# A change to a kernel

A Trainium2 kernel in raw Bass. Each change is traced through the code before it is run; then its result is given, and at the end why.

## The inputs

The reference program's inputs, by name, type and shape:

~~~text
x: float32 [4096, 128]
adj: float32 [4096, 4096]
L0_gnn_d_list: float32 [3, 4096]
L0_gnn_weight: float32 [128, 128]
L0_gnn_filt: float32 [3, 4096]
L0_gnn_bias: float32 [128]
L1_gnn_t: float32 [1]
L1_gnn_alpha: float32 [1]
L1_gnn_W: float32 [128, 128]
L1_gnn_b: float32 [128]
L2_gnn_W1: float32 [128, 128]
L2_gnn_b1: float32 [128]
L2_gnn_W2: float32 [128, 128]
L2_gnn_b2: float32 [128]
L3_gnn_W: float32 [128, 256]
L3_gnn_b: float32 [128]
~~~

## The kernel

This version passes the check below. Parts that the changes do not touch are left out, as marked.

~~~python
from contextlib import ExitStack
import concourse.bass as bass
from concourse import mybir
F32 = mybir.dt.float32
F16 = mybir.dt.float16
BF16 = mybir.dt.bfloat16
U32 = mybir.dt.uint32
ALU = mybir.AluOpType
ACT = mybir.ActivationFunctionType
AXX = mybir.AxisListType.X
P = 128
CHUNK = 512
TPC = CHUNK // P
KEPT = 7
UNIT = 5
STORES = [(0, 3), (3, 5)]
LAG = 4
ROW_PIECES = 2
X_PARTS = 4
TOP = 4
WIDE = 4
WIDE5 = 6
# ... lines 23 to 38 stand in the diff
Y_SCALE = {-1: 256.0, 0: 16.0, 1: 128.0, 2: 512.0, 3: 512.0, 4: 128.0}
OPERAND = [0, 1, 0, 1, 1, 0]
def gnn_kernel(nc, x, adj, d_list, w0, filt, bias0, alpha, w1, b1, wz, bz, w2, b2, w3, b3, out):
    N, D = x.shape
    JD = d_list.shape[0]
    KT = N // P
    NCH = N // CHUNK
    NAT_UNITS = KT // TPC
    XT_PART = KT // X_PARTS
    UPC = (KT - KEPT) // UNIT
    assert D == P and UPC * UNIT + KEPT == KT and NCH % 2 == 0
    at_dram = nc.dram_tensor("at_scratch", [NCH, UPC, P, UNIT * 2 * CHUNK], F16).ap()
    x_dram = [None, nc.dram_tensor("x1_scratch", [N, D], F32).ap(), nc.dram_tensor("x2_scratch", [N, D], F32).ap(),
              nc.dram_tensor("x3_scratch", [N, D], F32).ap()]
    x_dram[0] = x
    y_dram = nc.dram_tensor("y_scratch", [N, D], F32).ap()
    part_dram = nc.dram_tensor("part_scratch", [NCH, P, CHUNK], F32).ap()
    with ExitStack() as ctx:
# ... lines 57 to 62 left out
        kept = sb("kept", [P, NCH, KEPT, 2, CHUNK], F16)
        slot_elems = UNIT * 2 * CHUNK
        nat_elems = TPC * CHUNK * 2
# ... lines 66 to 74 left out
        near = [region[:, near_end - (s + 1) * 2 * N:near_end - s * 2 * N].bitcast(F32) for s in range(2)]
        tile_elems = 2 * CHUNK
# ... lines 77 to 86 left out
        zT = yop[0][:, :, :, :].rearrange("p h t f -> p h (t f)")
# ... lines 88 to 90 left out
        hT = sb("hT", [P, CHUNK], F32)
        xT = sb("xT", [P, CHUNK], F32)
# ... lines 93 to 96 left out
        gath_all = sb("gath_all", [P, TPC, TOP, D], F32)
        gath = [gath_all[:, t, :, :] for t in range(TPC)]
        sqT = gath_all[:, :, :, :].rearrange("p t r f -> p (t r f)").bitcast(BF16)
# ... lines 100 to 107 left out
        ident16 = wT[:, 0, 0:D // 2].bitcast(BF16)
        bias = {k: sb(f"bias{k}", [P, D], F32) for k in (1, 2, 3)}
        bias[4], bias[5] = bias[2], bias[1]
        alpha_c = sb("alpha_c", [P, 1], F32)
        alpha_acc = sb("alpha_acc", [P, 1], F32)
        one_alpha = sb("one_alpha", [P, 1], F32)
        eps_ln = sb("eps_ln", [P, 1], F32)
        eps_d2 = sb("eps_d2", [P, 1], F32)
        scale = sb("scale", [P, KT], F32)
        rs_part = [sb(f"rs_part{b}", [P, NAT_UNITS, TPC], F32) for b in range(2)]
        rs = sb("rs", [P, KT], F32)
        inv_deg = sb("inv_deg", [P, KT], F32)
        zero_deg = rs_part[1][:, :, :].rearrange("p u t -> p (u t)")
        dinv = sb("dinv", [P, KT], F32)
        dinv2 = inv_deg
        droot = dinv
        stats = sb("stats", [P, TPC, 6], F32)
        mv = sb("mv", [P, TPC, 2], F32)
        std = sb("std", [P, TPC], F32)
# ... lines 127 to 133 stand in the diff
        idx_homes = [wz_sb[:, :], wT[:, 0, :]]
        idx_tiles = D // 8
        S = bias[3][:, :].rearrange("p (t r) -> p t r", r=TOP)
        def idx8(i):
            return idx_homes[i // idx_tiles].bitcast(U32).rearrange("p (t r) -> p t r", r=8)[:, i % idx_tiles, :]
        dinv2y = scale
        acc = [ps(f"acc{b}", [P, CHUNK]) for b in range(2)]
        pt = [ps(f"pt{b}", [P, CHUNK]) for b in range(4)]
        pnat = ps("pnat", [P, TPC, D])
# ... lines 143 to 149 stand in the diff
        util_nat = pt[3][:, :].rearrange("p (t f) -> p t f", t=TPC)
        wide5 = wide + [pt[0][:, :], pt[1][:, :]]
        def late_acc(p, c):
            if p == 4:
                return wide[c] if c < WIDE else pt[c % 2][:, :]
            return wide5[c] if c < len(wide5) else wide[c - len(wide5)]
        par_loaded, late_loaded, consts, ident_made = [sem(f"par_loaded{q}") for q in range(2)], sem("late_loaded"), sem("consts"), sem("ident_made")
        x0_loaded = [sem(f"x0_loaded{q}") for q in range(X_PARTS)]
        y0_ready = sem("y0_ready")
        setup_pe, setup_dve = sem("setup_pe"), sem("setup_dve")
        nat_loaded = [sem(f"nat_loaded{s}") for s in range(4)]
        rows_summed_act, rows_summed_dve = sem("rows_summed_act"), sem("rows_summed_dve")
        tr_done, high_done, low_done = sem("tr_done"), sem("high_done"), sem("low_done")
        stage_used = sem("stage_used")
        stage_stored = [[sem(f"stage_stored{s}_{part}") for part in range(len(STORES))] for s in range(2)]
        unit_loaded = [sem(f"unit_loaded{s}") for s in range(UPC)]
        unit_used = sem("unit_used")
        acc_full, hT_ready, nat_full, nat_read = sem("acc_full"), sem("hT_ready"), sem("nat_full"), sem("nat_read")
        xT_full, xT_ready, zT_read = sem("xT_full"), sem("xT_ready"), sem("zT_read")
# ... lines 169 to 176 left out
        sq_ready, sqT_full, sqT_ready = sem("sq_ready"), sem("sqT_full"), sem("sqT_ready")
        near_full, near_copied, near_used = sem("near_full"), sem("near_copied"), sem("near_used")
        d2_ready, S_ready, deg_ready, root_ready = sem("d2_ready"), sem("S_ready"), sem("deg_ready"), sem("root_ready")
        dinv_ready, yhi_ready, yw_full, yw_ready = sem("dinv_ready"), sem("yhi_ready"), sem("yw_full"), sem("yw_ready")
# ... lines 181 to 190 left out
        def nth(passes, p, c):
            return passes.index(p) * NCH + c + 1
        ALL = [0, 1, 2, 3, 4, 5]
        XT = [2, 3, 4, 5]
        XTS = [2, 4, 5]
# ... lines 196 to 206 left out
        LATE = ([(4, c, u) for c in range(WIDE, NCH) for u in range(UPC)]
# ... lines 208 to 227 left out
        def rows(t, c):
            return t[bass.ds(c * CHUNK, CHUNK), :].rearrange("(t p) f -> p t f", p=P)
        def per_row(v, c):
            return v[:, bass.ds(c * TPC, TPC)].unsqueeze(2).to_broadcast([P, TPC, D])
        def over_tiles(v):
            return v[:, :].unsqueeze(1).to_broadcast([P, TPC, D])
# ... lines 234 to 242 left out
        def _(sp):
            def load_natural(c, par, m):
                for u in range(NAT_UNITS):
# ... lines 246 to 253 left out
                    sp.dma_start(nat[s], adj[bass.ds(c * CHUNK, CHUNK), u * CHUNK:(u + 1) * CHUNK]
                                 .rearrange("(t p) k -> p t k", p=P)).then_inc(nat_loaded[s], 16)
                    if first(c) and u < X_PARTS:
                        q = slice(u * XT_PART, (u + 1) * XT_PART)
# ... lines 258 to 273 left out
            for k, (c, u, k0) in enumerate(UNITS1):
# ... lines 275 to 282 left out
                sp.dma_start(ring[u][:, k0:, :, :].rearrange("p k h n -> p (k h n)"),
                             at_dram[c, u, :, k0 * 2 * CHUNK:]).then_inc(unit_loaded[u], 16)
            def stream(p):
                def units(c, par, m):
                    for u in range(UPC):
                        if u == UPC - 1:
                            sp.wait_ge(acc_full, p * NCH + c)
                        elif p == 2 and first(c):
                            sp.wait_ge(unit_used, used1(UNITS1.index(units1(u)[-1])))
                        else:
                            sp.wait_ge(unit_used, used1(len(UNITS1)) + ((p - 2) * NCH + c - 1) * (UPC - 1) + u + 1)
                        sp.dma_start(ring[u].rearrange("p k h n -> p (k h n)"),
                                     at_dram[bass.ds(c, 1), u, :, :].rearrange("c p n -> (c p) n")
# ... lines 296 to 307 left out
            for kt in range(KEPT, KT):
                u, k = divmod(kt - KEPT, UNIT)
                for c in range(WIDE):
                    n = (kt - KEPT) * WIDE + c
                    if n == REGION_TILES:
                        sp.wait_ge(zT_read, NCH)
                    if n >= TILE_SLOTS:
                        sp.wait_ge(tile_used, n - TILE_SLOTS + 1)
                    sp.dma_start(tiles[n % TILE_SLOTS].rearrange("p h n -> p (h n)"),
                                 at_dram[c, u, :, k * 2 * CHUNK:(k + 1) * 2 * CHUNK]
                                 ).then_inc(tile_loaded[n % TILE_SLOTS], 16)
                if kt in LATE_AT:
                    sp.wait_ge(near_used, KT - 1 if LATE_AT[kt] == 0 else KT)
                    load_late(LATE_AT[kt])
            sp.wait_ge(acc_full, nth(ALL, 4, WIDE - 1))
            sp.wait_ge(yop_ready, nth(YOP, "y", NCH - 1))
            sp.wait_ge(xT_full, nth(XT, 4, NCH - 1))
            for b in range(2):
                sp.wait_ge(y_stored[b], 16 * NCH // 2)
            for k in range(len(LATE_AT), len(LATE)):
                load_late(k)
# ... lines 329 to 340 stand in the diff
                pool.dma_start(dst, src).then_inc(par_loaded[1], 16)
            def store_units(c, par, m):
                for u in range(UPC):
                    s = (par * UPC + u) % 2
                    for part, (k0, k1) in enumerate(STORES):
                        pool.wait_ge(low_done, c * KT + KEPT + u * UNIT + k1)
                        pool.nop(nofuse=True)
                        cols = slice(k0 * 2 * CHUNK, k1 * 2 * CHUNK)
                        pool.dma_start(at_dram[bass.ds(c, 1), u, :, cols].rearrange("c p n -> (c p) n"),
                                       stage_flat[s][:, cols]).then_inc(stage_stored[s][part], 16)
            each_chunk(pool, store_units)
            def load_xin(p, source, c, first):
                if not first:
                    pool.wait_ge(xin_free, nth(XIN, p, c) - 1)
                pool.nop(nofuse=True)
                pool.dma_start(xin[:, :, :], rows(source, c)).then_inc(xin_loaded, 16)
# ... lines 357 to 360 left out
            for c in range(NCH):
# ... lines 362 to 365 left out
                if c >= 2:
                    pool.dma_start(xT[:, :], part_dram[c, :, :]).then_inc(part_loaded, 16)
# ... lines 368 to 379 left out
            def step(ins):
                steps[0] = steps[0] + 1
                ins.then_inc(chain_pool, 1)
                pool.wait_ge(chain_pool, steps[0])
            def distances(g_tiles, g):
                pool.wait_ge(near_used, (g + 1) * TPC)
                step(nc.gpsimd.tensor_scalar(S[:, g_tiles, :], top8[:, g_tiles, 0:TOP], -2.0 / (Z_SCALE * Z_SCALE), None,
                                             ALU.mult))
                step(nc.gpsimd.tensor_tensor(S[:, g_tiles, :], S[:, g_tiles, :],
                                             sq[:, g_tiles].unsqueeze(2).to_broadcast([P, TPC, TOP]), ALU.add))
                nc.gpsimd.tensor_scalar(S[:, g_tiles, :], S[:, g_tiles, :], 0.0, None, ALU.max).then_inc(d2_ready, 1)
            def degree_sums(g_tiles, g):
                pool.wait_ge(S_ready, 2 * g + 2)
                step(nc.gpsimd.tensor_tensor(droot[:, g_tiles], rs[:, g_tiles], S[:, g_tiles, 0], ALU.add))
                for r in range(1, TOP):
                    last = nc.gpsimd.tensor_tensor(droot[:, g_tiles], droot[:, g_tiles], S[:, g_tiles, r], ALU.add)
                    if r < TOP - 1:
                        step(last)
                last.then_inc(deg_ready, 1)
            def scales(g_tiles, g):
                pool.wait_ge(dinv_ready, g + 1)
                nc.gpsimd.tensor_tensor(S[:, g_tiles, :], S[:, g_tiles, :], dinv2[:, g_tiles].unsqueeze(2)
                                        .to_broadcast([P, TPC, TOP]), ALU.mult).then_inc(S_scaled, 1)
            def low_y(g_tiles, g):
# ... lines 404 to 409 left out
                step(last)
                nc.gpsimd.tensor_tensor(yop[1][:, 1, g_tiles, :], x2, yop[1][:, 0, g_tiles, :], ALU.subtract
                                        ).then_inc(yop_ready, 1)
            for g in range(NCH):
                for stage_of in (distances, degree_sums, scales, low_y):
                    stage_of(slice(g * TPC, (g + 1) * TPC), g)
                pool.wait_ge(yw_ready, g + 1)
# ... lines 417 to 421 left out
            pool.wait_ge(near_full, KT * NCH)
# ... lines 423 to 428 left out
            for c in range(NCH):
                for t in range(TPC):
                    if c > 0:
                        pool.wait_ge(gath_used, (c - 1) * TPC + t + 1)
                    for r in range(TOP):
                        pool.indirect_dma_start(gath[t][:, r, :], None, y_dram,
                                                bass.IndirectOffsetOnAxis(ap=idx8(c * TPC + t)[:, r:r + 1], axis=0)
# ... lines 436 to 442 left out
        def act_epilogue(act, p, c, par):
            n = nth(ALL, p, c)
            if p in (2, 5):
# ... lines 446 to 450 left out
                nc.scalar.activation(xT[:, :], turned[:, :], ACT.Copy,
                                     scale=one_alpha[:, 0:1] if p == 2 else 1.0).then_inc(xT_ready, 1)
            if p in (0, 3, 4, 5) or (p == 1 and isinstance(c, int) and c < 2):
                act.wait_ge(acc_full, n)
                if not (p == 0 and isinstance(c, int) and c == 0):
                    act.wait_ge(nat_full, n - 1)
                nc.scalar.activation(hT[:, :], late_acc(p, c) if p >= 4 else acc[par][:, :], ACT.Copy,
                                     scale=1.0 / (A_SCALE * Y_SCALE[p - 1])).then_inc(hT_ready, 1)
            if p in (1, 2, 5):
                act_finish(act, p, c)
        def act_finish(act, p, c):
            act.wait_ge(var_ready, nth(XIN, p, c))
            nc.scalar.activation(std[:, :], mv[:, :, 1], ACT.Sqrt, bias=eps_ln[:, 0:1]).then_inc(std_ready, 1)
            target = {1: x_dram[1], 2: x_dram[2], 4: x_dram[3], 5: out}[p]
            act.wait_ge(xout_ready, nth(XIN, p, c))
            act.nop(nofuse=True)
            act.dma_start(rows(target, c), xout[:, :, :]).then_inc(xout_stored, 16)
        @block.scalar
# ... lines 469 to 475 stand in the diff
                    act.wait_ge(tr_done, g + 1)
                    if kt < KEPT:
                        dst = kept[:, bass.ds(c, 1), kt, 0, :].rearrange("p c n -> p (c n)")
                    else:
                        u = (kt - KEPT) // UNIT
                        s = (par * UPC + u) % 2
                        if (kt - KEPT) % UNIT == 0 and not (isinstance(c, int) and c * UPC + u < 2):
                            if u == 1:
                                act.wait_ge(acc_full, c)
                            else:
                                act.wait_ge(stage_used, c * (UPC - 1) + u - 1 if u > 1 else c * (UPC - 1))
                        for part, (k0, k1) in enumerate(STORES):
                            if (kt - KEPT) % UNIT == k0 and not (isinstance(c, int) and c * UPC + u < 2):
                                act.wait_ge(stage_stored[s][part], 16 * (m * UPC + (par * UPC + u) // 2))
                        dst = stage[s][:, (kt - KEPT) % UNIT, 0, :]
                    nc.scalar.activation(dst, pt[kt % 4][:, :], ACT.Copy, scale=A_SCALE).then_inc(high_done, 1)
                    if kt % 2 == 1:
                        u, t = divmod(kt, TPC)
# ... lines 494 to 501 left out
                        nc.scalar.activation(discard[:, 0:CHUNK], nat[u % 4][:, t, :], ACT.Copy,
                                             accum_out=rs_part[par][:, u, t:t + 1]).then_inc(rows_summed_act, 1)
                    if kt == 7 and not first(c):
                        act_epilogue(act, 0, c - 1, 1 - par)
                    if kt == KT - 2 and not (isinstance(c, int) and c < 2):
                        act.wait_ge(part_full, c - 1)
                        if not isinstance(c, int) or c > 2:
                            act.wait_ge(part_stored, 16 * (c - 2))
                        nc.scalar.activation(xT[:, :], pxT[:, :], ACT.Copy, scale=1.0 / (A_SCALE * Y_SCALE[0])
                                             ).then_inc(part_ready, 1)
                        act.wait_ge(part_ready, c - 1)
                        act.dma_start(part_dram[bass.ds(c, 1), :, :].rearrange("c p n -> (c p) n"), xT[:, :]
                                      ).then_inc(part_stored, 16)
            each_chunk(act, split_high, 4)
            act_epilogue(act, 0, NCH - 1, 1)
            act.wait_ge(deg_ready, 1)
            nc.scalar.activation(droot[:, :], rs[:, :], ACT.Sqrt).then_inc(root_ready, 1)
            for p in (1, 2):
# ... lines 520 to 534 stand in the diff
            with act.Fori(2, NCH // 2 - 1) as pair:
                third(pair * 2, 0, pair)
                third(pair * 2 + 1, 1, pair)
            third(NCH - 2, 0, NCH // 2 - 1)
            act_epilogue(act, 3, NCH - 1, 1)
            copy_near(0, range(FIRST_NEAR))
            copy_squares(NCH - 1, 1)
            copy_near(0, range(FIRST_NEAR, NCH))
            def weights(g):
                tiles_g = slice(g * TPC, (g + 1) * TPC)
                act.wait_ge(d2_ready, g + 1)
                nc.scalar.activation(S[:, tiles_g, :], S[:, tiles_g, :], ACT.Sqrt, bias=eps_d2[:, 0:1]).then_inc(S_ready, 1)
                act.wait_ge(S_ready, 2 * g + 1)
                nc.scalar.activation(S[:, tiles_g, :], S[:, tiles_g, :], ACT.Exp, scale=-0.5).then_inc(S_ready, 1)
            def degrees(g):
                tiles_g = slice(g * TPC, (g + 1) * TPC)
                act.wait_ge(deg_ready, g + 2)
                nc.scalar.activation(droot[:, tiles_g], droot[:, tiles_g], ACT.Sqrt).then_inc(root_ready, 1)
            def turned_x2(g):
# ... lines 554 to 556 left out
                nc.scalar.activation(xT[:, :], late_turn[:, :], ACT.Copy).then_inc(xT_ready, 1)
            def high_y(g):
                act.wait_ge(dinv_ready, g + 1)
                act.wait_ge(x2_loaded[g % 2], 16 * (g // 2 + 1))
                for t in range(TPC):
                    kt = g * TPC + t
                    last = nc.scalar.activation(yop[1][:, 0, kt, :], x2_in[g % 2][:, t, :], ACT.Copy,
                                                scale=dinv2y[:, kt:kt + 1])
                last.then_inc(yhi_ready, 1)
            def scale_yw(g):
                act.wait_ge(yw_full, g + 1)
                if g >= 2:
                    act.wait_ge(y_stored[g % 2], 16 * (g // 2))
                for t in range(TPC):
                    kt = g * TPC + t
                    last = nc.scalar.activation(yw[g % 2][:, t, :], util_nat[:, t, :], ACT.Copy,
                                                scale=dinv2[:, kt:kt + 1])
                last.then_inc(yw_ready, 1)
            for i in range(KT + TPC + 1):
# ... lines 576 to 582 stand in the diff
                        turned_x2(g)
                        weights(g)
                    elif step_of == 1:
                        degrees(g)
                    elif step_of == 2:
                        high_y(g)
                    else:
                        scale_yw(g)
            act.wait_ge(xT_ready, nth(XTS, 4, NCH - 1))
            for c in range(SUMS_AHEAD):
                act_epilogue(act, 4, c, None)
            for c in range(NCH):
                act_finish(act, 4, c)
                if c + SUMS_AHEAD < NCH:
                    act_epilogue(act, 4, c + SUMS_AHEAD, None)
            for c in range(NCH):
                act_epilogue(act, 5, c, None)
            act.wait_ge(xout_stored, 16 * nth(XIN, 5, NCH - 1))
        @block.vector
        def _(dve):
            count = [0]
            def step(ins):
                count[0] = count[0] + 1
                ins.then_inc(chain_dve, 1)
                dve.wait_ge(chain_dve, count[0])
# ... lines 608 to 620 left out
            def split(p, src, c):
                buf = yop[OPERAND[p + 1]]
                hi, lo = buf[:, 0, bass.ds(c * TPC, TPC), :], buf[:, 1, bass.ds(c * TPC, TPC), :]
                step(nc.vector.tensor_scalar(hi, src, Y_SCALE[p], None, ALU.mult))
                nc.vector.scalar_tensor_tensor(lo, src, Y_SCALE[p], hi, ALU.mult, ALU.subtract).then_inc(yop_ready, 1)
            def layernorm(p, c):
                for t in range(TPC):
                    last = nc.vector.bn_stats(stats[:, t, :], t_nat[:, t, :])
                step(last)
                dve.nop(nofuse=True)
                for t in range(TPC):
                    last = nc.vector.bn_aggr(mv[:, t, :], stats[:, t, :])
                last.then_inc(var_ready, 1)
                dve.wait_ge(std_ready, nth(XIN, p, c))
                step(nc.vector.reciprocal(rstd[:, :], std[:, :]))
# ... lines 636 to 642 left out
            def residual_bias():
                dve.wait_ge(res_loaded, 16 * TPC)
                for half in range(2):
                    held = res_rows(half, 0, NCH).rearrange("p c t f -> p (c t) f")
                    step(nc.vector.tensor_tensor(held, held, bias[4][:, :].unsqueeze(1).to_broadcast([P, 2 * NCH, D]), ALU.add))
            def residual(c):
                dve.wait_ge(nat_full, nth(ALL, 4, c))
                for t in range(TPC):
                    half, within = divmod(t, TPC // 2)
# ... lines 652 to 655 left out
            def mix_tile(c, t):
                dve.wait_ge(gath_loaded[t], 16 * TOP * (c + 1))
                step(nc.vector.tensor_tensor(gath[t], gath[t], S[:, c * TPC + t, :].unsqueeze(2)
                                             .to_broadcast([P, TOP, D]), ALU.mult))
                nc.vector.tensor_reduce(t_nat[:, t, :], gath[t].rearrange("p r f -> p f r"), AXX, ALU.add
                                        ).then_inc(gath_used, 1)
            def close_mix(c):
                dve.wait_ge(gath_used, (c + 1) * TPC)
                dve.wait_ge(nat_read, nth(ALL, 4, c))
                for half in range(2):
                    tiles_h = slice(half * TPC // 2, (half + 1) * TPC // 2)
                    last = nc.vector.tensor_tensor(t_nat[:, tiles_h, :], t_nat[:, tiles_h, :], res_rows(half, c, 1)[:, 0, :, :],
                                                   ALU.add)
                step(last)
                layernorm(4, c)
                split(4, xout[:, :, :], c)
            def epilogue(p, c, par):
                n = nth(ALL, p, c)
                if p == 2:
                    dve.wait_ge(xT_ready, nth(XTS, p, c))
                    dve.wait_ge(acc_full, n)
                    dve.wait_ge(nat_full, n - 1)
                    nc.vector.scalar_tensor_tensor(hT[:, :], acc[par][:, :], alpha_acc[:, 0:1], xT[:, :], ALU.mult,
                                                   ALU.add).then_inc(hT_ready, 1)
                if p == 1 and not (isinstance(c, int) and c < 2):
# ... lines 681 to 683 left out
                    nc.vector.scalar_tensor_tensor(hT[:, :], acc[par][:, :], 1.0 / (A_SCALE * Y_SCALE[0]), xT[:, :],
                                                   ALU.mult, ALU.add).then_inc(hT_ready, 1)
                dve.wait_ge(nat_full, n)
                if p == 1:
# ... lines 688 to 691 left out
                    step(nc.vector.tensor_tensor(t_nat[:, :, :], t_nat[:, :, :], over_tiles(bias[1]), ALU.add))
                if p in (2, 3):
# ... lines 694 to 696 left out
                    step(nc.vector.tensor_tensor(t_nat[:, :, :], t_nat[:, :, :], over_tiles(bias[p]), ALU.add))
# ... lines 698 to 700 left out
                if p == 5:
                    dve.wait_ge(x3_loaded[c % X3_BUFFERS], 16 * (c // X3_BUFFERS + 1))
                    step(nc.vector.scalar_tensor_tensor(t_nat[:, :, :], t_nat[:, :, :], 0.0, gath[c % X3_BUFFERS],
                                                        ALU.max, ALU.add))
                    dve.sem_inc(x3_used, 1)
                if p == 2:
                    dve.wait_ge(xin_loaded, 16 * nth(XINL, p, c))
                    step(nc.vector.scalar_tensor_tensor(t_nat[:, :, :], t_nat[:, :, :], 0.0, xin[:, :, :],
                                                        ALU.max, ALU.add))
                    dve.sem_inc(xin_free, 1)
                if p == 3:
                    if isinstance(c, int) and c == 0:
                        dve.wait_ge(xout_stored, 16 * nth(XIN, 2, NCH - 1))
                    else:
                        dve.wait_ge(xT_full, nth(XT, 3, c) - 1)
                    step(nc.vector.scalar_tensor_tensor(xout[:, :, :], t_nat[:, :, :], 0.1, t_nat[:, :, :],
                                                        ALU.mult, ALU.max))
                    dve.sem_inc(z_ready, 1)
                    step(nc.vector.tensor_tensor(xin[:, :, :], xout[:, :, :], xout[:, :, :], ALU.mult))
                    step(nc.vector.tensor_reduce(sq[:, bass.ds(c * TPC, TPC)], xin[:, :, :], AXX, ALU.add))
                    if not (isinstance(c, int) and c < 2):
                        dve.wait_ge(sqT_full, c - 1)
# ... lines 723 to 731 stand in the diff
                    zh = zT[:, 0, bass.ds(c * CHUNK, CHUNK)]
                    step(nc.vector.tensor_scalar(zh, pxT[:, :], Z_SCALE, None, ALU.mult))
                    nc.vector.scalar_tensor_tensor(zT[:, 1, bass.ds(c * CHUNK, CHUNK)], pxT[:, :], Z_SCALE, zh,
                                                   ALU.mult, ALU.subtract).then_inc(zT_read, 1)
                    return
                layernorm(p, c)
                if p == 2:
                    step(nc.vector.tensor_tensor(t_nat[:, :, :], xout[:, :, :], per_row(dinv, c), ALU.mult))
                    split(2, t_nat[:, :, :], c)
                elif p != LAST:
                    split(p, xout[:, :, :], c)
            rows_j = JD * KT
            def y0_part(q):
                tiles_q = slice(q * XT_PART, (q + 1) * XT_PART)
                dve.wait_ge(x0_loaded[q], 16)
                step(nc.vector.tensor_scalar(yop[0][:, 0, tiles_q, :], x0[:, tiles_q, :], Y_SCALE[-1], None, ALU.mult))
                nc.vector.scalar_tensor_tensor(yop[0][:, 1, tiles_q, :], x0[:, tiles_q, :], Y_SCALE[-1],
                                               yop[0][:, 0, tiles_q, :], ALU.mult, ALU.subtract).then_inc(y0_ready, 1)
            def setup_products():
                for loaded in par_loaded:
                    dve.wait_ge(loaded, 16 * PARAMS // 2)
                step(nc.vector.tensor_tensor(hT[0:rows_j, P:2 * P], hT[0:rows_j, 0:P], hT[0:rows_j, P:2 * P], ALU.mult))
                step(nc.vector.tensor_tensor(hT[0:rows_j, 0:P], hT[0:rows_j, 0:P], hT[0:rows_j, P:2 * P], ALU.mult))
# ... lines 755 to 771 left out
            def split_low(c, par, m):
                for kt in range(KT):
                    g = c * KT + kt
                    dve.wait_ge(high_done, g + 1)
                    if kt < KEPT:
                        hi = kept[:, bass.ds(c, 1), kt, 0, :].rearrange("p c n -> p (c n)")
                        lo = kept[:, bass.ds(c, 1), kt, 1, :].rearrange("p c n -> p (c n)")
# ... lines 779 to 781 left out
                    nc.vector.scalar_tensor_tensor(lo, pt[kt % 4][:, :], A_SCALE, hi, ALU.mult,
                                                   ALU.subtract).then_inc(low_done, 1)
                    if first(c) and kt in (4, 11, 18):
                        y0_part((4, 11, 18).index(kt) + 1)
# ... lines 786 to 789 left out
                    if kt % 2 == 0:
                        u, t = divmod(kt, TPC)
# ... lines 792 to 801 left out
                nc.vector.tensor_reduce(rs[:, bass.ds(c * TPC, TPC)], rs_part[par][:, :, :].rearrange("p u t -> p t u"),
                                        AXX, ALU.add).then_inc(rows_closed, 1)
            each_chunk(dve, split_low)
            scale_projected(NCH - 1)
            counted(0, NCH - 1, lambda: split_projected(NCH - 1))
            close(0)
            dve.wait_ge(rows_closed, NCH)
            dve.sem_inc(deg_ready, 1)
            step(nc.vector.tensor_scalar(inv_deg[:, :], rs[:, :], alpha_c[:, 0:1], one_alpha[:, 0:1], ALU.mult, ALU.add))
            step(nc.vector.tensor_scalar(zero_deg[:, :], inv_deg[:, :], 0.0, None, ALU.is_equal))
            step(nc.vector.tensor_tensor(inv_deg[:, :], inv_deg[:, :], zero_deg[:, :], ALU.add))
            step(nc.vector.reciprocal(inv_deg[:, :], inv_deg[:, :]))
            step(nc.vector.tensor_scalar(zero_deg[:, :], zero_deg[:, :], -1.0, 1.0, ALU.mult, ALU.add))
            step(nc.vector.tensor_tensor(inv_deg[:, :], inv_deg[:, :], zero_deg[:, :], ALU.mult))
            dve.wait_ge(root_ready, 1)
            step(nc.vector.reciprocal(dinv[:, :], droot[:, :]))
            def epilogues(p):
                each_chunk(dve, lambda c, par, m: counted(p, c, lambda: epilogue(p, c, par)))
                close(p)
# ... lines 821 to 826 stand in the diff
                step(nc.vector.max(top8[:, i, :], near[i % 2]))
                nc.vector.max_index(idx8(i), top8[:, i, :], near[i % 2]).then_inc(near_used, 1)
            def inverse(g):
                g_tiles = slice(g * TPC, (g + 1) * TPC)
                dve.wait_ge(root_ready, g + 2)
                step(nc.vector.reciprocal(dinv2[:, g_tiles], droot[:, g_tiles]))
                nc.vector.tensor_scalar(dinv2y[:, g_tiles], dinv2[:, g_tiles], Y_SCALE[3], None, ALU.mult
                                        ).then_inc(dinv_ready, 1)
            for i in range(KT + TPC - 1):
                if i < KT:
                    search(i)
                g, step_of = divmod(i - TPC + 1, TPC)
                if g >= 0 and step_of == 2:
                    inverse(g)
            dve.wait_ge(S_scaled, NCH)
            dve.wait_ge(late_loaded, 16 * LATE_PARAMS)
# ... lines 843 to 853 left out
        def pe_turn(pe, p, c, x3=None):
# ... lines 855 to 868 left out
            if p == 4:
                pe.wait_ge(xT_ready, nth(XTS, 4, c) - 1)
                if c > 0:
                    pe.wait_ge(yw_ready, c)
            elif not first(c):
                if p == 3:
                    pe.wait_ge(zT_read, c)
                else:
                    pe.wait_ge(xT_ready, nth(XTS, p, c) - 1)
            elif p == 3:
                pe.wait_ge(xT_ready, nth(XTS, 2, NCH - 1))
            elif p == 5:
                pe.wait_ge(xT_ready, nth(XTS, 4, NCH - 1))
                pe.wait_ge(yw_ready, NCH)
# ... lines 883 to 886 left out
        def pe_project(pe, p, c):
            n = nth(ALL, p, c)
            pe.wait_ge(hT_ready, n)
            if p == 5:
                pe.wait_ge(xT_ready, nth(XTS, 5, c))
            if not (p == 0 and first(c)):
                pe.wait_ge(nat_read, n - 1)
            into = late_nat if p >= 4 else pnat[:, :, :]
            for t in range(TPC):
                h = hT[:, t * P:(t + 1) * P]
                if p == 1:
                    last = nc.tensor.transpose(into[:, t, :], h, ident[:, :])
                elif p == 5:
                    nc.tensor.matmul(into[:, t, :], xT[:, t * P:(t + 1) * P], wT[:, 1, :], start=True, stop=False)
                    last = nc.tensor.matmul(into[:, t, :], h, wT[:, 2, :], start=False, stop=True)
                else:
                    w = {0: w0_sb[:, :], 2: wT[:, 0, :], 3: wz_sb[:, :], 4: w2_sb[:, :]}[p]
                    last = nc.tensor.matmul(into[:, t, :], h, w, start=True, stop=True)
            last.then_inc(nat_full, 1)
        def pe_project_x2(pe, g):
            pe.wait_ge(xT_ready, nth(XTS, 4, g))
            for t in range(TPC):
                last = nc.tensor.matmul(util_nat[:, t, :], xT[:, t * P:(t + 1) * P], w2_sb[:, :], start=True, stop=True)
            last.then_inc(yw_full, 1)
        def pe_squares(pe, c, par):
            pe.wait_ge(sq_ready, c + 1)
# ... lines 913 to 919 stand in the diff
        SQUARES_AT = 26
        def pe_epilogue_at(pe, kt, p, c):
            if TURN_AT.get(p) == kt:
                pe_turn(pe, p, c)
            if PROJECT_AT[p] == kt:
                pe_project(pe, p, c)
        def products(p, into, kt, high, low, first_tile=0, last_tile=KT - 1):
            y = yop[OPERAND[p]]
            nc.tensor.matmul(into, y[:, 0, kt, :], high, start=(kt == first_tile), stop=False)
            nc.tensor.matmul(into, y[:, 0, kt, :], low, start=False, stop=False)
            return nc.tensor.matmul(into, y[:, 1, kt, :], high, start=False, stop=(kt == last_tile))
        @block.tensor
        def _(pe):
            pe.wait_ge(ident_made, 3)
            rows_j = JD * KT
            def setup_transposes():
# ... lines 936 to 942 left out
            def stored(c, par, kt):
                if kt < KEPT:
                    return [kept[:, bass.ds(c, 1), kt, h, :].rearrange("p c n -> p (c n)") for h in range(2)]
# ... lines 946 to 976 left out
            def transposing_chunk(c, par, m):
                for kt in range(KT):
# ... lines 979 to 983 left out
                    def turn(t):
                        ins = nc.tensor.transpose(pt[kt % 4][:, t * P:(t + 1) * P],
# ... lines 986 to 1008 left out
            def product_pass(p, before):
                source = p - 1
                def chunk(c, par, m):
                    n = nth(ALL, p, c)
                    pe.wait_ge(hT_ready, n - 2)
                    for kt in range(KT):
# ... lines 1015 to 1019 left out
                        if kt < KEPT:
                            hi, lo = (kept[:, bass.ds(c, 1), kt, h, :].rearrange("p c n -> p (c n)") for h in range(2))
                        else:
                            u = (kt - KEPT) // UNIT
                            if p == 1 and (c, u, (kt - KEPT) % UNIT) in UNITS1:
                                pe.wait_ge(unit_loaded[u], 16 * (units1(u).index((c, u, (kt - KEPT) % UNIT)) + 1))
# ... lines 1026 to 1028 left out
                        last = products(p, acc[par][:, :], kt, hi, lo, start)
                        if kt == KT - 1:
                            last.then_inc(acc_full, 1)
                        elif kt >= KEPT and (kt - KEPT) % UNIT == UNIT - 1:
                            last.then_inc(unit_used, 1)
                        if not first(c):
                            pe_epilogue_at(pe, kt - start, p, c - 1)
                            if p == 3 and kt == SQUARES_AT:
                                pe_squares(pe, c - 1, 1 - par)
                        else:
                            pe_epilogue_at(pe, kt, before, NCH - 1)
                if p == 1:
                    for c in range(NCH):
                        chunk(c, c % 2, c // 2)
                else:
                    each_chunk(pe, chunk)
# ... lines 1045 to 1078 stand in the diff
                        n = (kt - KEPT) * WIDE + c
                        pe.wait_ge(tile_loaded[n % TILE_SLOTS], 16 * (n // TILE_SLOTS + 1))
                        hi, lo = (tiles[n % TILE_SLOTS][:, h, :] for h in range(2))
                    last = products(4, late_acc(4, c), kt, hi, lo)
                    if kt == KT - 1:
# ... lines 1084 to 1101 stand in the diff
                    pe_project_x2(pe, NCH - 1)
            pe_project(pe, 4, 0)
            pe.wait_ge(near_copied, KT * NCH)
            def chunk_columns(p, c, kts, last_tile=KT - 1):
                for kt in kts:
                    if kt < KEPT:
                        hi, lo = (kept[:, c, kt, h, :] for h in range(2))
                    else:
                        u, within = divmod(kt - KEPT, UNIT)
                        k = LATE.index((p, c, u))
                        slot = LATE_SLOTS[k]
                        if within == 0:
                            pe.wait_ge(late_loaded_unit[slot], 16 * late_loads(k))
                        hi, lo = (ring[slot][:, within, h, :] for h in range(2))
                    last = products(p, late_acc(p, c), kt, hi, lo, 0, last_tile)
                    if kt >= KEPT and within == UNIT - 1 and not ends_chunk(k):
                        last.then_inc(late_used, 1)
                return last
            for c in range(WIDE, NCH):
                if c - 2 >= WIDE:
# ... lines 1122 to 1127 left out
            def bank_left(c):
                if c < len(wide5):
                    return nth(ALL, 4, c if c < WIDE else c + NCH - len(wide5))
# ... lines 1131 to 1184 left out
~~~

## The check

Each version is built for the chip and then run in the instruction-level simulator with its race detector on. The run must end, and the outputs must be finite and agree with the reference within bounds. A version can fail by a data race, a semaphore race, a deadlock, NaN or inf, wrong values, a read of memory that it has not written, or a refusal by the build. The simulator fills memory that was never written with NaN and refuses most reads of bytes that still belong to an earlier tile.

## Change 1, to the kernel above

~~~diff
--- before.py
+++ after.py
@@ -23,16 +23,19 @@
 REGION_TILES = 5
 TILE_SLOTS = 8
 LATE_ORDER = [4, 3, 2, 0, 1]
-NEAR_BANKS = 3
+NEAR_BANKS = 4
+FIRST_BANKS = 3
+GROUP = 32
+COPY_ORDER = [0, 1, 2, 3, 7, 4, 5, 6]
 LAST = 5
 X3_BUFFERS = 3
-WIDE_AT = {8: 0, 9: 1, 11: 2, 12: 7, 14: 3, **{i: i - 8 for i in range(16, 32)}}
+WIDE_AT = {i: i - 8 for i in range(8, 32)}
 FIRST_NEAR = 5
 SUMS_AHEAD = 4
 FINISH_AT = {(6, 0): 0, (6, 9): 1, (6, 18): 2, (6, 27): 3, (7, 4): 4, (7, 13): 5, (7, 22): 6}
 RESIDUAL_AT = {(0, 2): [0], (0, 3): [1], (0, 4): [2], (1, 1): [3], **{(c, 3): [c + 3] for c in range(1, 5)}}
 PROJECT4_AT = {(4, 6): 1, (4, 15): 2, (4, 26): 3, (5, 12): 4, (6, 12): 5, (7, 12): 6}
-WIDE_REST = [4, 5, 6, 24, 25, 26, 27, 28, 29, 30, 31]
+WIDE_REST = [24, 25, 26, 27, 28, 29, 30, 31]
 LATE_AT = {25: 0, 27: 1, 29: 2}
 A_SCALE = 64.0
 Z_SCALE = 16.0
@@ -127,7 +130,8 @@
         rstd = sb("rstd", [P, TPC], F32)
         sq = rs_part[0][:, :, :].rearrange("p u t -> p (u t)")
         sq_rest = zero_deg
-        sq_parts = [stats[:, 2 * b:2 * b + 1, :].rearrange("p t k -> p (t k)").bitcast(BF16).rearrange("p (t k) -> p t k", t=TPC)
+        sq_spread = xT[:, :].bitcast(BF16)
+        sq_parts = [sq_spread[:, b * CHUNK:(b + 1) * CHUNK].rearrange("p (t q r) -> p t q r", t=TPC, q=NEAR_BANKS)
                     for b in range(2)]
         ones3 = sb("ones3", [P, P], BF16)
         top8 = hT[:, 0:KT * 8].rearrange("p (t r) -> p t r", r=8)
@@ -143,7 +147,11 @@
         pxT = ps("pxT", [P, CHUNK])
         setup_rows = pnat[:, 0, 0:JD * KT]
         def sq_bank(par):
-            return pt[3][:, :].bitcast(BF16)[0:3, par * CHUNK:(par + 1) * CHUNK]
+            return pt[3][:, :].bitcast(BF16)[:, par * CHUNK:(par + 1) * CHUNK]
+        def near_bank(i, j):
+            return pt[j % (NEAR_BANKS if i > 0 else FIRST_BANKS)]
+        def copies(i, j):
+            return i * NCH + (COPY_ORDER.index(j) if i > 0 else j) + 1
         wide = [acc[0][:, :], acc[1][:, :], pnat[:, :, :].rearrange("p t f -> p (t f)"), pxT[:, :]]
         late_nat = pt[2][:, :].rearrange("p (t f) -> p t f", t=TPC)
         late_turn = pt[3]
@@ -329,12 +337,10 @@
         @block.gpsimd
         def _(pool):
             pool.memset(ident[:, :], 0.0).then_inc(ident_made, 1)
-            pool.memset(ones3[:, :], 0.0).then_inc(ident_made, 1)
+            pool.memset(ones3[:, :], 1.0).then_inc(ident_made, 1)
             pool.memset(eps_ln[:, :], 1e-5).then_inc(consts, 1)
             pool.memset(eps_d2[:, :], 1e-10).then_inc(consts, 1)
-            pool.memset(gath_all[:, :, :, :], 0.0).then_inc(consts, 1)
             pool.wait_ge(ident_made, 2)
-            pool.memset(ones3[0:3, :], 1.0).then_inc(consts, 1)
             pool.affine_select(out=ident[:, :], in_=ident[:, :], compare_op=ALU.not_equal, fill=1.0, base=0,
                                pattern=[[-1, P]], channel_multiplier=1).then_inc(ident_made, 1)
             for dst, src in PARAM_LOADS[1::2]:
@@ -469,7 +475,7 @@
         def _(act):
             for dst, src in PARAM_LOADS[::2]:
                 act.dma_start(dst, src).then_inc(par_loaded[0], 16)
-            act.wait_ge(consts, 3)
+            act.wait_ge(consts, 2)
             def split_high(c, par, m):
                 for kt in range(KT):
                     g = c * KT + kt
@@ -520,15 +526,14 @@
                 each_chunk(act, lambda c, par, m, p=p: act_epilogue(act, p, c, par))
             def copy_squares(c, par):
                 act.wait_ge(sqT_full, c + 1)
-                nc.scalar.activation(sqT[0:3, bass.ds(c * CHUNK, CHUNK)], sq_bank(par), ACT.Copy).then_inc(sqT_ready, 1)
+                nc.scalar.activation(sqT[:, bass.ds(c * CHUNK, CHUNK)], sq_bank(par), ACT.Copy).then_inc(sqT_ready, 1)
             def third(c, par, m):
                 act_epilogue(act, 3, c, par)
                 copy_squares(c, par)
             def copy_near(i, columns):
                 for j in columns:
-                    n = i * NCH + j
-                    act.wait_ge(near_full, n + 1)
-                    nc.scalar.activation(near[i % 2][:, j * CHUNK:(j + 1) * CHUNK], pt[n % NEAR_BANKS][:, :],
+                    act.wait_ge(near_full, copies(i, j))
+                    nc.scalar.activation(near[i % 2][:, j * CHUNK:(j + 1) * CHUNK], near_bank(i, j)[:, :],
                                          ACT.Copy).then_inc(near_copied, 1)
             for c in range(4):
                 third(c, c % 2, c // 2)
@@ -576,7 +581,7 @@
                 if 0 < i < KT:
                     if i >= 2:
                         act.wait_ge(near_used, i - 1)
-                    copy_near(i, range(NCH))
+                    copy_near(i, COPY_ORDER)
                 g, step_of = divmod(i - TPC - 1, TPC)
                 if g >= 0:
                     if step_of == 0:
@@ -723,9 +728,10 @@
                     step(nc.vector.tensor_scalar(sq_rest[:, 0:TPC], sq[:, bass.ds(c * TPC, TPC)],
                                                  -0.5 * Z_SCALE * Z_SCALE, None, ALU.mult))
                     for k in range(3):
-                        step(nc.vector.tensor_copy(sq_parts[par][:, :, k], sq_rest[:, 0:TPC]))
+                        step(nc.vector.tensor_copy(sq_parts[par][:, :, :, k],
+                                                   sq_rest[:, 0:TPC].unsqueeze(2).to_broadcast([P, TPC, NEAR_BANKS])))
                         if k < 2:
-                            step(nc.vector.tensor_tensor(sq_rest[:, 0:TPC], sq_rest[:, 0:TPC], sq_parts[par][:, :, k],
+                            step(nc.vector.tensor_tensor(sq_rest[:, 0:TPC], sq_rest[:, 0:TPC], sq_parts[par][:, :, 0, k],
                                                          ALU.subtract))
                     dve.sem_inc(sq_ready, 1)
                     dve.wait_ge(xT_full, nth(XT, 3, c))
@@ -821,6 +827,7 @@
             epilogues(1)
             epilogues(2)
             step(nc.vector.tensor_copy(ident16, ident[:, :]))
+            step(nc.vector.memset(sq_spread, 0.0))
             epilogues(3)
             def search(i):
                 dve.wait_ge(near_copied, (i + 1) * NCH)
@@ -913,7 +920,8 @@
             if not (isinstance(c, int) and c < 2):
                 pe.wait_ge(sqT_ready, c - 1)
             for t in range(TPC):
-                last = nc.tensor.transpose(sq_bank(par)[:, t * P:(t + 1) * P], sq_parts[par][:, t, :], ident16)
+                last = nc.tensor.transpose(sq_bank(par)[:, t * P:(t + 1) * P],
+                                           sq_parts[par][:, t, :, :].rearrange("p q r -> p (q r)"), ident16)
             last.then_inc(sqT_full, 1)
         TURN_AT = {2: 2, 3: 20}
         PROJECT_AT = {0: 11, 1: 4, 2: 10, 3: 3}
@@ -1045,34 +1053,60 @@
             product_pass(1, 0)
             product_pass(2, 1)
             product_pass(3, 2)
-            def closeness(i, columns):
+            def closeness(i, j):
                 zh, zl = (zT[:, h, i * P:(i + 1) * P] for h in range(2))
+                cols = slice(j * CHUNK, (j + 1) * CHUNK)
+                into = near_bank(i, j)[:, :]
+                nc.tensor.matmul(into, zh, zT[:, 0, cols], start=True, stop=False)
+                nc.tensor.matmul(into, zh, zT[:, 1, cols], start=False, stop=False)
+                nc.tensor.matmul(into, zl, zT[:, 0, cols], start=False, stop=False)
+            def squares(i, j):
+                cols = slice(j * CHUNK, (j + 1) * CHUNK)
+                group = slice(j % NEAR_BANKS * GROUP, j % NEAR_BANKS * GROUP + 3)
+                nc.tensor.matmul(near_bank(i, j)[:, :], ones3[group, :], sqT[group, cols], start=False, stop=True
+                                 ).then_inc(near_full, 1)
+            def first_row(columns):
                 for j in columns:
-                    n = i * NCH + j
-                    cols = slice(j * CHUNK, (j + 1) * CHUNK)
-                    into = pt[n % NEAR_BANKS][:, :]
-                    if n >= NEAR_BANKS:
-                        pe.wait_ge(near_copied, n - NEAR_BANKS + 1)
-                    nc.tensor.matmul(into, zh, zT[:, 0, cols], start=True, stop=False)
-                    nc.tensor.matmul(into, zh, zT[:, 1, cols], start=False, stop=False)
-                    nc.tensor.matmul(into, zl, zT[:, 0, cols], start=False, stop=False)
-                    nc.tensor.matmul(into, ones3[:, :], sqT[:, cols], start=False, stop=True).then_inc(near_full, 1)
+                    if j >= FIRST_BANKS:
+                        pe.wait_ge(near_copied, copies(0, j - FIRST_BANKS))
+                    closeness(0, j)
+                    squares(0, j)
+            def first_banks(i):
+                g, step_of = divmod(i - TPC - 2, TPC)
+                for j in range(NEAR_BANKS):
+                    if i == 1 and j < FIRST_BANKS:
+                        pe.wait_ge(near_copied, max(copies(0, k) for k in range(NCH) if k % FIRST_BANKS == j))
+                    if i > 1:
+                        pe.wait_ge(near_copied, copies(i - 1, j + NEAR_BANKS))
+                    if j == NEAR_BANKS - 1 and g >= 0 and step_of == 0:
+                        pe.wait_ge(xT_ready, nth(XTS, 4, g))
+                    if j == NEAR_BANKS - 1 and g >= 0 and step_of == 3:
+                        pe.wait_ge(yw_ready, g + 1)
+                    closeness(i, j)
+                for j in range(NEAR_BANKS):
+                    squares(i, j)
+            def second_banks(i):
+                for j in range(NEAR_BANKS, NCH):
+                    pe.wait_ge(near_copied, copies(i, j - NEAR_BANKS))
+                    closeness(i, j)
+                for j in COPY_ORDER[NEAR_BANKS:]:
+                    squares(i, j)
             pe.wait_ge(zT_read, NCH - 1)
             pe.wait_ge(sqT_ready, NCH - 1)
-            closeness(0, range(1))
+            first_row(range(1))
             pe_project(pe, 3, NCH - 1)
-            closeness(0, range(1, 3))
+            first_row(range(1, 3))
             pe_turn(pe, 3, NCH - 1)
-            closeness(0, range(3, 5))
+            first_row(range(3, 5))
             pe_squares(pe, NCH - 1, 1)
-            closeness(0, range(5, NCH - 1))
+            first_row(range(5, NCH - 1))
             pe.wait_ge(sqT_ready, NCH)
             pe.wait_ge(zT_read, NCH)
             pe.wait_ge(late_loaded, 16 * LATE_PARAMS)
-            closeness(0, range(NCH - 1, NCH))
-            def wide_products(kt):
+            first_row(range(NCH - 1, NCH))
+            def wide_products(kt, columns=range(WIDE)):
                 pe.wait_ge(yop_ready, nth(YOP, "y", kt // TPC))
-                for c in range(WIDE):
+                for c in columns:
                     if kt < KEPT:
                         hi, lo = (kept[:, c, kt, h, :] for h in range(2))
                     else:
@@ -1084,18 +1118,24 @@
                         last.then_inc(acc_full, 1)
                     elif kt >= KEPT:
                         last.then_inc(tile_used, 1)
-            for i in range(KT):
-                if i > 0:
-                    closeness(i, range(NCH))
+            for i in range(1, KT):
+                first_banks(i)
+                if i in WIDE_AT:
+                    wide_products(WIDE_AT[i], range(WIDE // 2))
+                second_banks(i)
+                if i in WIDE_AT:
+                    wide_products(WIDE_AT[i], range(WIDE // 2, WIDE))
                 g, step_of = divmod(i - TPC - 1, TPC)
                 if g >= 0 and step_of == 0:
+                    pe.wait_ge(near_copied, copies(i, NCH - 1))
                     pe_turn(pe, 4, g)
-                if g >= 0 and step_of == 1:
+                if g >= 0 and step_of == 3:
+                    pe.wait_ge(near_copied, copies(i, NCH - 1))
                     pe_project_x2(pe, g)
-                if i in WIDE_AT:
-                    wide_products(WIDE_AT[i])
             for n, kt in enumerate(WIDE_REST):
                 wide_products(kt)
+                if n == 0:
+                    pe.wait_ge(near_copied, copies(KT - 1, NCH - 1))
                 if n == 0:
                     pe_turn(pe, 4, NCH - 1)
                 if n == 1:
~~~

### Trace

1. The diff in order.
 - Constants: NEAR_BANKS becomes 4; FIRST_BANKS=3, GROUP=32 and COPY_ORDER are new; WIDE_AT maps i=8..31 to kt=0..23; WIDE_REST becomes 24..31.
 - `sq_parts` moves from `stats` to `xT` viewed as bf16.
 - `sq_bank` covers all partitions of pt[3]; `near_bank` and `copies` are new.
 - Pool: ones3 is all 1.0, and the `gath_all` memset and the second ones3 memset go. ACT waits `consts` for 2.
 - ACT: `copy_squares` takes all partitions and `copy_near` follows COPY_ORDER.
 - DVE: broadcast copies into `sq_parts`, and a memset of `sq_spread`.
 - PE: transposes of 128 columns, `closeness` split from `squares`, new waits on `near_copied`, `xT_ready` and `yw_ready`, and `pe_project_x2` moved from step_of 1 to step_of 3.

 Sizes: N=4096 fits KT=32, NCH=8, TPC=4, UPC=5 (5*5+7=32).

2. Shapes of `sq_parts`. xT is 512 fp32, so 1024 bf16; each half is 512 = 4 tiles * 4 groups * 32. r is therefore 32 = GROUP, and one tile is 128 contiguous columns. The transpose puts entry (q, r) on partition 32q+r. `squares` reads partitions 32q..32q+2, which hold the three parts. The other rows are zeros from `memset(sq_spread, 0.0)`, so nothing unwritten reaches sqT.

3. Is xT free when the memset runs? Its users in pass 2 are the ACT copy (`xT_ready`) and the DVE `scalar_tensor_tensor`. DVE has waited for `xT_ready` of chunk 7 and then for `nat_full`, which PE reaches only after `hT_ready`. So both accesses are over. XTS is [2, 4, 5], so pass 3 does not write xT. The next writer is `turned_x2`, behind ACT's own `sqT_full` wait for chunk 7. Ordered.

4. Reuse of a half: chunk c waits `sqT_full` >= c-1, which is the transpose of chunk c-2. The broadcast input [P,4,4] matches its output, and the subtraction reads [P,4] from q=0. Each op is stepped.

5. Pool constants. `ident_made` gets 1 (ident), 2 (ones3), 3 (affine_select); PE waits for 3, so ones3 is covered. `consts` now totals 2 and ACT waits for 2. sqT is written over 8*512 = 4096 columns on all partitions by `copy_squares`, with `sqT_ready` before the reads, so the removed zero fill is not needed by the printed readers. Other waits on `consts`, if any, are not printed.

6. Could PE write one half of pt[3] while ACT reads the other? `pe_squares(c)` needs `sq_ready` c+1, hence `nat_full` for chunk c, hence `hT_ready`, which ACT issues after `copy_squares(c-1)` on its strict FIFO queue. No overlap.

7. The `squares` matmul: K=3 starting at partition 0/32/64/96, both operands alike. The Trainium skill's TensorE page allows those row positions, and its PSUM page says different row tiles must not write one bank at once. Consecutive `squares` for i>0 go to banks 0,1,2,3 and then 3,0,1,2, with full-array closeness matmuls between the two runs. In row 0 consecutive `squares` go to different banks, and one that reuses a bank comes behind PE's `near_copied` wait for the copy of that bank's previous column. Each bank keeps one open group: start=True in `closeness`, stop in `squares`.

8. Near counts. `near_full` in row i rises for j = 0,1,2,3,7,4,5,6, the ACT order. `copies(i,7)` = 8i+5 and `copies(i,4..6)` = 8i+6..8. Row 1 waits for 7, 8 and 6 for banks 0, 1, 2, the last row-0 users k=6, 7, 5. Bank 3 is covered by `sqT_ready` NCH. Row 2: bank 0 waits 14, bank 3 waits 13. Second half of row i: 8i+1..8i+4. All agree. ACT's `near_used` wait of i-1 protects `near[i % 2]`.

9. pt[3] as `late_turn` and `util_nat`. The turn at i=5 waits `copies(5,7)`=45, with j=7 copied. At i=6 `first_banks` has divmod(0,4)=(0,0) and waits `xT_ready` for g=0 before bank 3. The projection at i=8 waits 69; at i=9 divmod(3,4)=(0,3) waits `yw_ready` 1. These match ACT, where `scale_yw(0)` falls at i=8.

10. Does every g still get its projection after the move? `for i in range(1, KT)` with `divmod(i - TPC - 1, TPC)` = divmod(i-5, 4).
 - step_of 0: i=5,9,...,29, so turns g=0..6.
 - step_of 3: i=8,12,16,20,24,28, so projections g=0..5.
 - i=31 gives divmod(26,4)=(6,2). g=6 at step_of 3 would need i=32, outside the loop.

 The old step_of 1 put g=6 at i=30, inside.

11. Does the tail supply g=6? At n=0: `wide_products(24)`, a wait on `copies(31,7)`=253, and `pe_turn(pe, 4, NCH - 1)`. At n=1: `pe_project_x2(pe, NCH - 1)`, which is g=7. The next line is `pe_project(pe, 4, 0)`. No line projects g=6.

12. Consequence, with values. Each projection increments `yw_full` once, so it stands at 6 after the loop.
 - PE at n=0: kt=24 needs yop for group 6. ACT's `high_y(6)` is at i=31, and Pool's `low_y(6)` follows after `yw_ready` 6, so this passes. 253 is reached as well.
 - `pe_turn(4, 7)`: `pe.wait_ge(xT_ready, nth(XTS, 4, 7) - 1)` is 15, given by g=6's copy. Then `if c > 0: pe.wait_ge(yw_ready, c)` needs 7.
 - `yw_ready` 7 comes only from ACT's `scale_yw(6)` at i=32, which first runs `act.wait_ge(yw_full, g + 1)`, that is 7.
 - `yw_full` 7 could come only from PE's g=7 projection, behind the blocked turn.

 PE waits for ACT and ACT for PE. Pool also stops at `pool.wait_ge(yw_ready, g + 1)` for g=6.

13. Remaining: wide halves. Splitting columns into 0-1 and 2-3 keeps n=(kt-KEPT)*4+c in ascending order, as SP loads them. At i=8, kt=0 needs yop group 0, which needs ACT's i=7 step; PE has issued all of row 7 by then. No earlier stall appears in the printed lines.

14. Weighing. The bank counts, the zeros in xT and the row groups all close. The missing projection of g=6 stands on every schedule: `yw_full` stays at 6 while ACT needs 7, and PE sits at `yw_ready` 7. No earlier fault was found, so the forecast is a deadlock.

Verdict before the run: it deadlocks (chance of passing: 4 in 100).

### Result

The version deadlocked.

~~~text
DeadlockException: Deadlock detected!
simulate(): machine quiescent with 15 timeline(s) still parked — deadlock:
  Core 0: PE waits for ACT, ACT waits for PE.
  The program has branches, so an instruction said to be still to come may never run.
  Core 0: PE is stuck at I-12998 (Matmult, kernel.py:892): yw_ready (Sem168) is 6 and must be >= 7. ACT I-4041 (Activation, kernel.py:577) would add 1, but comes 4 instructions after I-4037, where ACT is stuck; 1 more instruction would add to it.
  Core 0: ACT is stuck at I-4037 (EventSemaphore, just before kernel.py:577): yw_full (Sem167) is 6 and must be >= 7. PE I-13023 (Matmult, kernel.py:916) would add 1, but comes 20 instructions after I-12998, where PE is stuck.
  Core 0: SP is stuck at I-894 (DMACopy, kernel.py:324): tile_used (Sem181) is 72 and must be >= 73. PE I-13006 (Matmult, kernel.py:938) would add 1, but comes 7 instructions aft
~~~

## Trying a fix

Steps 10 to 12 found it: PE's `yw_ready` 6 of 7 and ACT's `yw_full` 6 of 7 are the missing projection of g=6. SP's `tile_used` 72 of 73 only follows; the message is cut there. The tail must project group 6 before `pe_turn(pe, 4, NCH - 1)`.

~~~diff
--- before.py
+++ after.py
@@ -1137,4 +1137,5 @@
                 if n == 0:
                     pe.wait_ge(near_copied, copies(KT - 1, NCH - 1))
+                    pe_project_x2(pe, NCH - 2)
                 if n == 0:
                     pe_turn(pe, 4, NCH - 1)
~~~

The added call raises `yw_full` to 7, so `scale_yw(6)` gives `yw_ready` 7 and the turn of g=7 proceeds. Its bank, pt[3], is free after the wait for 253, and its own `xT_ready` wait covers xT. Group 7's projection brings `yw_full` to 8. The remaining risk is in the late passes, which the deadlock hid: left-out readers of the zeroed `gath_all`, or the numerical bounds. No printed line points to either. Chance of passing: 88 in 100.

The patched version passed the check.

The run confirms the cause: the added projection of group 6 ends the circular wait, and outputs pass; the patched version was not run on a chip. The change's loop order stays. Within n=0, though, turn 7 now waits for `scale_yw(6)` with no `wide_products` call in between. The forecast's "zeroed `gath_all`" is zeroed only before the change, which deletes its memset.

## Why change 1 failed

The rule is the code's semaphore arithmetic: a wait for the seventh increment passes only if a seventh producer is issued ahead of whatever that wait holds up.

Before the change, `pe_project_x2(pe, g)` ran at `step_of == 1`, so group 6 was projected at i=30, inside the loop, and the tail had to supply only group 7.

A chip would hang as well (not run): the Trainium skill's page on debugging hangs lists unsatisfiable semaphore waits as a cause.

The trace in hindsight. The forecast was right. Steps 10 to 12 decided it: the list of i values for step_of 3, the search of the tail for g=6, and the two blocked waits.

Step 3's words "XTS is [2, 4, 5], so pass 3 does not write xT" and "The next writer is `turned_x2`" are too wide: they hold for the ACT copies only, since the DVE copies into `sq_parts` write xT in pass 3, and step 4 orders those. Recounted: `copies(31,7)` = 253, `nth(XTS, 4, 7) - 1` = 15, and the row-1 waits 7, 8 and 6.

Step 12's "so this passes" rests partly on the left-out body of `low_y` and the unprinted YOP list; `tile_used` at 72, which is 18 tiles (kt=7 to 24) times four columns, shows that kt=24 did finish. Step 5 left other `consts` waits open; the patched version ran to the end, so none of them blocks. The trace named no second fault, and the run showed none.

To carry over. When a call in an unrolled pipeline moves to another step of its group, list the loop index for the first and last groups and check that the loop or its tail still issues each one, and not behind a wait that cannot pass without it.
